# A change to a kernel

A Trainium2 kernel in raw Bass. Each change is traced through the code before it is run; then its result is given, and at the end why.

## The inputs

From the reference program:

~~~python
kernel_name = 'mk_seq_postln_d1_jaxref_r4_cf3726'
_drawn_inputs = setup_inputs
def setup_inputs(seed: int=0):
    np.random.seed(seed)
    _w = jnp.asarray
    def _L0_attn_setup():
        import jax, jax.numpy as jnp
        import numpy as np
        import math
        D_MODEL = 256
        N_HEADS = 16
        D_HEAD = D_MODEL // N_HEADS
        key = jax.random.key(seed)
        k1, k2, k3 = jax.random.split(key, 3)
        x = jax.random.normal(k1, (4, 512, D_MODEL), dtype=jnp.float32)
        s = 1.0 / math.sqrt(D_MODEL)
        W_qkv = jax.random.uniform(k2, (3 * D_MODEL, D_MODEL), jnp.float32, -s, s)
        W_proj = jax.random.uniform(k3, (D_MODEL, D_MODEL), jnp.float32, -s, s)
        return {'x': x, 'W_qkv': W_qkv, 'W_proj': W_proj}
    _L0_attn_in = _L0_attn_setup()
    def _L0_ffn_setup():
        import jax, jax.numpy as jnp
        import numpy as np
        DIM = 256
        HIDDEN = 768
        SCALE = 1.0 / 127.0
        def _dequant(w_int, dtype):
            return w_int.astype(dtype) * jnp.asarray(SCALE, dtype)
        key = jax.random.key(seed)
        k_x, k_g, k_u, k_d = jax.random.split(key, 4)
        x = jax.random.normal(k_x, (4, 512, DIM), dtype=jnp.float32)
        w_gate = jax.random.randint(k_g, (HIDDEN, DIM), -127, 128, dtype=jnp.int32)
        w_up = jax.random.randint(k_u, (HIDDEN, DIM), -127, 128, dtype=jnp.int32)
        w_down = jax.random.randint(k_d, (DIM, HIDDEN), -127, 128, dtype=jnp.int32)
        return {'x': x, 'w_gate': w_gate, 'w_up': w_up, 'w_down': w_down}
    _L0_ffn_in = _L0_ffn_setup()
    _d = {'L0_attn_x': _L0_attn_in['x'], 'L0_attn_W_qkv': _L0_attn_in['W_qkv'], 'L0_attn_W_proj': _L0_attn_in['W_proj'], 'L0_ffn_w_gate': _L0_ffn_in['w_gate'], 'L0_ffn_w_up': _L0_ffn_in['w_up'], 'L0_ffn_w_down': _L0_ffn_in['w_down']}
    _x0 = _d['L0_attn_x']
    _d['L0_attn_x'] = jax.random.normal(jax.random.fold_in(jax.random.key(seed), 1), (8, 1024, 256), dtype=_x0.dtype)
    del _x0
    return _d
def setup_inputs(seed=0):
    import zlib
    import numpy as np
    out = dict(_drawn_inputs(seed))
    spreads = {}
    factors = {}
    for name, (base, spread) in spreads.items():
        noise = np.random.default_rng([zlib.crc32(name.encode()), seed]).standard_normal(out[name].shape)
        drawn = base * np.exp(spread * noise) if base else spread * noise
        out[name] = jnp.asarray(drawn.astype(out[name].dtype))
    for name, factor in factors.items():
        out[name] = (out[name] * factor).astype(out[name].dtype)
    return out
~~~

## The kernel

This version passes the check below. Parts that the changes do not touch are left out, as marked.

~~~python
from contextlib import ExitStack
import concourse.bass as bass
from concourse import mybir
F32 = mybir.dt.float32
BF16 = mybir.dt.bfloat16
F16 = mybir.dt.float16
I32 = mybir.dt.int32
ALU = mybir.AluOpType
ACT = mybir.ActivationFunctionType
AX = mybir.AxisListType
RING = 3
def attention_order(groups, slots, diagonal, units, weights):
# ... lines 13 to 21 stand in the diff
    ns, nu, hg = len(slots), len(units), 4
    mx = nu
    pe = act = dve = pool = o_free = 0
# ... lines 25 to 39 stand in the diff
            could.append((max(bank[banks % 3], rows[st // hg // ns]), "st"))
        if pv in ready:
            could.append((max(ready[pv], o_free if slots[pv % ns][1] == 0 else 0), "pv"))
        best = None
        for avail, kind in could:
# ... lines 45 to 55 left out
        _, start, what = best
# ... lines 57 to 74 left out
        if what == "mT":
# ... lines 76 to 80 left out
            turned, banks = turned + 1, banks + 1
        elif what == "max":
            g, u = divmod(mx, nu)
            cols, masked, heads = units[u]
# ... lines 85 to 88 left out
            mx, pairs = mx + 1, pairs + 1
# ... lines 90 to 92 left out
        elif what == "wt":
# ... lines 94 to 97 left out
            turned_w, pairs = turned_w + 1, pairs + 1
        elif what == "pv":
            pe += PV[0] + slots[pv % ns][2] * PV[1]
            pv_end[pv] = pe
            g, s = divmod(pv, ns)
            order.append(("pv", g, s))
            pv += 1
            if s == ns - 1 or slots[s + 1][0] != slots[s][0]:
# ... lines 106 to 119 stand in the diff
    P = 128
    B, T, D = x.shape
    HID = w_gate.shape[0]
    H = 16
    DH = D // H
    NTOK = B * T
    CH = 512
    NCH = NTOK // CH
    TILES = CH // P
    KC = D // P
    HC = HID // P
    QT = T // P
    HG = 4
    NG = H // HG
    GROUPS = B * NG
# ... lines 135 to 139 left out
    PAIRS = [(HI, HI), (HI, LO), (LO, HI)]
# ... lines 141 to 146 left out
    HQ = QT // 2
    slots = [(0, kt, HQ - kt) for kt in range(HQ)]
# ... lines 149 to 158 left out
    NU = len(max_units)
    def unit_cols(unit):
        return min(QT // 2, unit[1] + 1 - QT // 2 * unit[2])
    def on_diagonal(unit):
        return unit[1] // (QT // 2) == unit[2]
    HALF_END = [HQ - 1, NS - 1]
    xf = x.rearrange("b t d -> (b t) d")
    of = out.rearrange("b t d -> (b t) d")
    x_tiles = xf.rearrange("(c p) d -> p c d", p=P)
# ... lines 168 to 176 stand in the diff
        def sem(name):
            return ctx.enter_context(nc.semaphore(name))
        ps = ctx.enter_context(nc.psum_tensor("ps", [P, 8, 512], F32))
        ident = sb("ident", [P, P], F32)
# ... lines 181 to 202 left out
        x1_hi_rows = sb("x1_hi_rows", [P, TILES, D], F16)
        x1_lo_rows = sb("x1_lo_rows", [P, TILES, D], F16)
        x1_hi = sb("x1_hi", [P, KC, CH], F16)
        x1_lo = sb("x1_lo", [P, KC, CH], F16)
        x_rows = [x1_hi_rows, x1_lo_rows]
        x_t = [[x1_hi, x1_lo], [sb("x_t_hi", [P, KC, CH], F16), sb("x_t_lo", [P, KC, CH], F16)]]
        parts = [[sb(f"parts{par}{m}", [P, 2, CH], F16) for m in range(4)] for par in range(2)]
        v_sb = [sb(f"v_sb{i}", [P, TILES, D], F32) for i in range(2)]
        wproj_n = sb("wproj_n", [P, KC, D], F32)
        wgate_b = sb("wgate_b", [P, HC, D], BF16)
        wup_b = sb("wup_b", [P, HC, D], BF16)
        wdown_b = sb("wdown_b", [P, KC, HID], BF16)
        x1 = [sb(f"x1_{i}", [P, TILES, D], F32) for i in range(2)]
        stats = sb("stats", [P, 2, TILES, 6], F32)
        mean_var = sb("mean_var", [P, 2, TILES, 2], F32)
        var_eps = sb("var_eps", [P, 2, TILES], F32)
        rstd = sb("rstd", [P, 2, TILES], F32)
        with ExitStack() as early:
            def sb_early(name, shape, dt):
                return early.enter_context(nc.sbuf_tensor(name, shape, dt))
# ... lines 223 to 226 left out
        with ExitStack() as middle:
            def sb_middle(name, shape, dt):
                return middle.enter_context(nc.sbuf_tensor(name, shape, dt))
            q_stack = [sb_middle(f"q_stack{i}", [P, HG // 2, T], F16) for i in range(4)]
            v_flat = [sb_middle(f"v_flat{i}", [P, QT, HG * DH], F32) for i in range(2)]
            k_stack = [sb_middle(f"k_stack{i}", [P, HG // 2, T], F16) for i in range(4)]
            unit_rows = sb_middle("unit_rows", [2, HG // 2, T], F16)
            v_ones = [sb_middle(f"v_ones{i}", [P, QT, HG, 32], F32) for i in range(2)]
            probs = [sb_middle(f"probs{i}", [P, HG, CH], F32) for i in range(RING)]
# ... lines 236 to 246 stand in the diff
        h_lo = sb("h_lo", [P, HC, CH], F16)
        z_sb = [sb(f"z_sb{i}", [P, TILES, D], F32) for i in range(2)]
        w_loaded = {n: sem(f"w_loaded_{n}") for n in ("qkv", "proj", "gate", "up", "down")}
# ... lines 250 to 281 left out
        s_ready = sem("s_ready")
        s_free = sem("s_free")
# ... lines 284 to 286 left out
        max_rows_loaded = sem("max_rows_loaded")
        st_ready = sem("st_ready")
        exp_done = sem("exp_done")
# ... lines 290 to 300 stand in the diff
        rstd_done = [sem("rstd1_done"), sem("rstd2_done")]
        x1_ready = sem("x1_ready")
        x1_hi_split = sem("x1_hi_split")
        x1_lo_split = sem("x1_lo_split")
        x1t_ready = [sem("x1t_hi_ready"), sem("x1t_lo_ready")]
        x1_done = [sem("x1_hi_done"), sem("x1_lo_done")]
# ... lines 307 to 324 left out
        for kc in range(KC):
# ... lines 326 to 328 left out
        for kc in range(KC):
# ... lines 330 to 335 left out
        for hc in range(0, HC, 2):
# ... lines 337 to 341 left out
        late_units = [u for u in units if u[0] != "qkv"]
# ... lines 343 to 349 left out
        def tile_cols(t):
            return slice(t * P, (t + 1) * P)
# ... lines 352 to 368 stand in the diff
        def qkv_bank(c, n):
            return 4 + (6 * c + n) % 4
        BANK_USES = GROUPS * (NE + 1)
        block = ctx.enter_context(nc.Block())
        @block.sync
        def _(sp):
            sp.dma_start(wqkv_n[:], w_qkv.rearrange("(r p) d -> p r d", p=P)).then_inc(w_loaded["qkv"], 16)
            for c in range(4):
                sp.dma_start(x_sb[c][:], x_tiles[:, c * TILES:(c + 1) * TILES, :]).then_inc(x_loaded[c], 16)
            sp.dma_start(wproj_n[:], w_proj.rearrange("(r p) d -> p r d", p=P)).then_inc(w_loaded["proj"], 16)
            sp.dma_start(wgate_n[:], w_gate.rearrange("(r p) d -> p r d", p=P)).then_inc(w_loaded["gate"], 16)
            sp.dma_start(wup_n[:], w_up.rearrange("(r p) d -> p r d", p=P)).then_inc(w_loaded["up"], 16)
            sp.dma_start(wdown_n[:], w_down.rearrange("(r p) d -> p r d", p=P)).then_inc(w_loaded["down"], 16)
            def load_stacks(n, blocks=range(len(PAIRS))):
                b, g = divmod(n, NG)
                for r in blocks:
                    pair = PAIRS[r]
                    for which, stack in ((0, q_stack), (1, k_stack)):
                        src = qk_dram[which, pair[which], g * HG * DH:(g + 1) * HG * DH, b * T:(b + 1) * T]
                        by_side = src.rearrange("(p i r) t -> i r p t", p=HG // 2, i=2)
                        for i in range(2):
                            row = i * SIDE + r * DH
                            sp.dma_start(stack[g][row:row + DH, :, :], by_side[i]).then_inc(stack_loaded[g], 16)
# ... lines 392 to 411 left out
            def chunk_a(c):
                if c + 4 < NCH:
                    sp.wait_ge(x_lo_split, c + 1)
                    sp.dma_start(x_sb[c % 4][:], x_tiles[:, (c + 4) * TILES:(c + 5) * TILES, :]
                                 ).then_inc(x_loaded[c % 4], 16)
                for m in range(4):
                    sp.wait_ge(qk_bank_free, 4 * c + 4 + m + 1)
# ... lines 419 to 425 left out
                sp.wait_ge(v_copied[0], c + 2)
                sp.wait_ge(v_copied[1], c + 2)
                sp.dma_start(v_tiles[:, c * TILES:(c + 1) * TILES, :], v_sb[c % 2][:]).then_inc(v_stored[c % 2], 16)
            def load_max_rows(n):
                sp.wait_ge(exp_done, 3 + bank_use["mT", n] + 1)
                for part in range(2):
                    for i in range(2):
                        row = i * SIDE + ROWS + part
                        sp.dma_start(q_stack[n % NG][row:row + 1, :, :].rearrange("r p (t c) -> r (p t) c", c=P),
                                     max_rows[part * NM + i * HG // 2 * QT:part * NM + (i + 1) * HG // 2 * QT, :]
# ... lines 436 to 458 stand in the diff
                    if step[1] == 0:
                        for par in range(2):
                            for m in range(4):
                                sp.wait_ge(parts_stored[par][m], 16 * (NCH // 2 + 1))
                            sp.wait_ge(v_stored[par], 16 * (NCH // 2 + 1))
                    sp.wait_ge(pv_done, RING + NS * (step[1] + 1))
                    load_stacks(step[1] + NG)
# ... lines 466 to 473 stand in the diff
            def store_out(c, par):
                sp.wait_ge(out_ready, c + 1)
                sp.dma_start(out_tiles[:, bass.ds(c * TILES, TILES), :], z_sb[par][:]).then_inc(out_stored[par], 16)
# ... lines 477 to 482 stand in the diff
            load_behind(NCH - 3, 1)
            for c in range(NCH - 4, NCH):
                store_out(c, c % 2)
            for par in range(2):
                sp.wait_ge(out_stored[par], 16 * (NCH // 2 + 1))
        @block.gpsimd
        def _(pool):
            pool.memset(ident[:], 0.0).then_inc(consts_ready, 1)
# ... lines 491 to 499 left out
            pool.tensor_copy(ident_bf[:], ident[:]).then_inc(consts_ready, 1)
            pool.tensor_copy(ident_f16[:], ident[:]).then_inc(consts_ready, 1)
# ... lines 502 to 521 left out
            for i in range(2):
                pool.memset(v_ones[i][:, :, :, DH:32], 1.0).then_inc(preset, 1)
# ... lines 524 to 534 left out
            def expand_v(n):
# ... lines 536 to 538 left out
                pool.tensor_copy(v_ones[n % 2][:, :, :, 0:DH],
                                 v_flat[n % 2][:].rearrange("p t (j d) -> p t j d", j=HG)).then_inc(v_expanded, 1)
            def mask(n, s):
                pool.wait_ge(exp_done, 3 + bank_use["st", n, s, HG - 1] + 1)
# ... lines 543 to 554 stand in the diff
                            inverse_deviation(0, ln1_step, 0)
            pool.sem_inc(h_lo_done, 3)
            def chunk_c(c, has_prev, has_next):
                for hc in range(HC):
                    if hc == 2 and has_next:
                        inverse_deviation(0, ln1_step, c + 1)
# ... lines 561 to 566 stand in the diff
            for c in range(1, NCH - 1):
                chunk_c(c, True, True)
            chunk_c(NCH - 1, True, False)
            inverse_deviation(1, ln2_step, NCH - 1)
        @block.scalar
        def _(act):
            act.sem_inc(xt_copied[0], 1)
            act.sem_inc(v_copied[0], 1)
            act.sem_inc(v_copied[1], 1)
            for m in range(4):
                for par in range(2):
                    act.sem_inc(parts_stored[par][m], 16)
# ... lines 579 to 598 left out
            def chunk_a(c):
# ... lines 600 to 608 left out
                for k in range(2):
                    act.wait_ge(v_ready, 2 * c + 4 + k + 1)
                    act.copy(v_sb[c % 2][:, 2 * k:2 * k + 2, :].rearrange("p t d -> p (t d)"),
                             ps[:, qkv_bank(c, 4 + k), :]).then_inc(v_copied[k], 1)
# ... lines 613 to 618 left out
            split_x_hi(1)
            for c in range(NCH):
# ... lines 621 to 626 stand in the diff
            scale_of_batch = act.alloc_register("scale_of_batch")
            act.wait_ge(scale_ready, B)
            def exponential(step):
                _, n, s, j = step
                w = slots[s][2] * P
                use = bank_use[step]
                act.wait_ge(st_ready, HG * (NS * n + s) + j + 1)
                if j == 0:
                    act.wait_ge(pv_done, NS * n + s + 1)
                act.activation(probs[(NS * n + s) % RING][:, j, 0:w], ps[:, 4 + use % 3, 0:w], ACT.Exp,
# ... lines 637 to 648 stand in the diff
                        act.reg_load(scale_of_batch, exp_scale[0:1, step[1] // NG:step[1] // NG + 1].bitcast(I32))
                    exponential(step)
                elif step[0] == "oC":
                    copy_o(*step[1:])
                elif step[0] == "mT":
# ... lines 654 to 661 stand in the diff
            def x1_high(c):
                act.wait_ge(x1t_ready[0], c + 1)
                act.copy(x1_hi[:], bank_f16(0)).then_inc(x1_done[0], 1)
            def chunk_c(c, par, has_next):
                for hc in range(HC + 1):
                    if hc < HC:
                        act.wait_ge(gate_ready, HC * c + hc + 1)
                        act.wait_ge(h_done, HC * c + hc + 1)
                        act.activation(silu[hc % 2][:], ps[:, 4 + 2 * (hc % 2), :], ACT.Silu,
                                       scale=W_SCALE).then_inc(silu_done, 1)
                    if hc == HC - 1 and has_next:
                        split_x1(c + 1, 1 - par)
                    if hc >= 1:
                        if hc == 1:
                            act.wait_ge(down_ready, 2 * c + 2)
                        act.wait_ge(h_done, HC * c + 2 + hc)
# ... lines 678 to 689 stand in the diff
        @block.vector
        def _(dve):
# ... lines 692 to 699 left out
            dve.sem_inc(xt_copied[1], 1)
            dve.sem_inc(qk_bank_free, 4)
            dve.sem_inc(s_free, 2)
            for par in range(2):
                dve.sem_inc(v_stored[par], 16)
            def split_x_lo(c):
# ... lines 706 to 708 left out
                dve.scalar_tensor_tensor(out=x_rows[LO][:], in0=x_sb[c % 4][:], scalar=x_scale[:, c // 2:c // 2 + 1],
                                         in1=x_rows[HI][:], op0=ALU.mult, op1=ALU.subtract).then_inc(x_lo_split, 1)
# ... lines 711 to 743 left out
            def row_maxima(step):
                use = pair_use[step]
                p, qt, half = unit = max_units[step[2]]
# ... lines 747 to 794 left out
            dve.tensor_scalar(w_scale[:], w_scale[:], 2.0, None, ALU.mult).then_inc(w_scale_step, 1)
# ... lines 796 to 802 left out
            split_w_lo(3)
            x_maximum(2)
# ... lines 805 to 831 stand in the diff
                                         in1=x_sb[par][:, 2 * k:2 * k + 2, :].rearrange("p t d -> p (t d)"),
                                         op0=ALU.mult, op1=ALU.add).then_inc(y_done, 1)
            def ln_stats(ln, step, c, buf, tiles):
                for t in tiles:
                    last = dve.bn_stats(stats[:, ln, t, :], buf[:, t, :])
                if TILES - 1 in tiles:
                    last.then_inc(step, 1)
            def ln_variance(ln, step, c):
                dve.wait_ge(step, 3 * c + 1)
                dve.sem_inc(dve_passed, 1)
                for t in range(TILES):
                    last = dve.bn_aggr(mean_var[:, ln, t, :], stats[:, ln, t, :])
                last.then_inc(step, 1)
                dve.wait_ge(step, 3 * c + 2)
                dve.tensor_scalar(var_eps[:, ln, :], mean_var[:, ln, :, 1], EPS, None, ALU.add).then_inc(step, 1)
            def ln_apply(ln, c, buf, done):
                dve.wait_ge(rstd_done[ln], c + 1)
                for t in range(TILES):
                    last = dve.tensor_scalar(buf[:, t, :], buf[:, t, :], mean_var[:, ln, t, 0:1],
                                             rstd[:, ln, t:t + 1], ALU.subtract, ALU.mult)
                last.then_inc(done, 1)
            for step in order:
                if step[0] == "max":
# ... lines 855 to 869 stand in the diff
                    ln_stats(0, ln1_step, 0, x1[0], range(TILES))
                    ln_variance(0, ln1_step, 0)
                    ln_apply(0, 0, x1[0], x1_ready)
            dve.sem_inc(h_done, 2)
            dve.sem_inc(z_done, 2)
            for par in range(2):
                dve.sem_inc(out_stored[par], 16)
            def z_banks(c, i, par):
                for k in range(2):
# ... lines 879 to 881 left out
                    dve.scalar_tensor_tensor(out=z_sb[par][:, 2 * k:2 * k + 2, :].rearrange("p t d -> p (t d)"),
                                             in0=ps[:, 2 + k, :], scalar=2.0 * W_SCALE,
                                             in1=x1[par][:, 2 * k:2 * k + 2, :].rearrange("p t d -> p (t d)"),
                                             op0=ALU.mult, op1=ALU.add).then_inc(z_done, 1)
# ... lines 886 to 888 left out
            def x1_low(c):
                dve.wait_ge(x1t_ready[1], c + 1)
                dve.tensor_copy(x1_lo[:], bank_f16(1)).then_inc(x1_done[1], 1)
            def hidden(c, hc):
                dve.wait_ge(silu_done, HC * c + hc + 1)
                dve.wait_ge(up_ready, HC * c + hc + 1)
# ... lines 895 to 901 stand in the diff
                hidden(c, 0)
                if has_next:
                    y_bank(n, ni, npar, 0)
                    y_bank(n, ni, npar, 1)
                hidden(c, 1)
                if has_next:
                    dve.wait_ge(y_done, 2 * n + 2)
                    ln_stats(0, ln1_step, n, x1[npar], range(TILES))
                    ln_variance(0, ln1_step, n)
                hidden(c, 2)
                hidden(c, 3)
                if has_next:
                    ln_apply(0, n, x1[npar], x1_ready)
                hidden(c, 4)
                hidden(c, 5)
                if has_next:
                    split_x1(n, npar)
                if has_prev:
                    dve.wait_ge(z_done, 2 * c + 2)
                    ln_stats(1, ln2_step, c - 1, z_sb[npar], range(TILES))
                    ln_variance(1, ln2_step, c - 1)
                if has_next:
# ... lines 924 to 940 stand in the diff
            ln_variance(1, ln2_step, NCH - 1)
            ln_apply(1, NCH - 1, z_sb[1], out_ready)
        @block.tensor
        def _(pe):
            def turn_weights(unit, b, ready):
                name, tiles, dst = unit
                for n, tile in enumerate(tiles):
                    last = pe.transpose(unit_bank(unit, b)[:, tile_cols(n)], tile,
                                        ident_bf[:] if name in casts else ident[:])
                last.then_inc(ready, 1)
# ... lines 951 to 954 left out
            pe.sem_inc(v_ready, 4)
            def turn_x(c):
                for part, split in ((HI, x_hi_split), (LO, x_lo_split)):
                    pe.wait_ge(split, c + 1)
                    pe.wait_ge(xt_copied[part], c + 1)
                    for kc in range(KC):
                        for t in range(TILES):
                            last = pe.transpose(bank_f16(part)[:, kc, tile_cols(t)],
# ... lines 963 to 970 left out
            def queries_or_keys(c, m):
                wait_for_bank(c, m)
                for kc in range(KC):
                    for w, part in ((HI, HI), (HI, LO), (LO, HI)):
                        last = pe.matmul(ps[:, qkv_bank(c, m), :], wqkv_t[w][:, kc, m * P:(m + 1) * P], x_t[c % 2][part][:, kc, :],
# ... lines 976 to 978 left out
            def scores_for_max(step):
                use = pair_use[step]
# ... lines 981 to 986 left out
                for p, c0 in ((0, 0), (1, CH // 2)) if p is None else ((p, 0),):
                    for i in range(2):
                        rows = slice(i * SIDE, i * SIDE + ROWS)
                        last = pe.matmul(ps[:, 2 * pair_of(use) + i, c0:c0 + w], q_stack[g][rows, p, tile_cols(qt)],
                                         k_stack[g][rows, p, half * CH:half * CH + w], start=True,
                                         stop=not on_diagonal(unit))
                    for h, cols in ((0, P), (1, SIDE)) if on_diagonal(unit) else ():
                        for i in range(2):
                            last = pe.matmul(ps[:, 2 * pair_of(use) + i, c0 + w - cols:c0 + w], one_of_half[sides[i], h, :],
                                             above[sides[i], i * SIDE:i * SIDE + cols], start=False, stop=h == 1)
                last.then_inc(s_ready, 1)
            def chunk_a(c):
# ... lines 999 to 1010 left out
                for k in range(2):
                    wait_for_bank(c, 4 + k)
                    for t in (2 * k, 2 * k + 1):
                        for kc in range(KC):
                            for part, w in ((HI, HI), (HI, LO), (LO, HI)):
                                last = pe.matmul(ps[:, qkv_bank(c, 4 + k), (t % 2) * D:(t % 2 + 1) * D],
# ... lines 1017 to 1039 left out
            def scores(step):
                _, n, s, j = step
                use = bank_use[step]
                half, kt, w = slots[s]
# ... lines 1044 to 1046 left out
                pe.wait_ge(exp_done, use + 1)
# ... lines 1048 to 1050 left out
                pe.matmul(ps[:, 4 + use % 3, 0:w * P], k_stack[n % NG][rows, p, tile_cols(kt)],
                          q_stack[n % NG][rows, p, q0:q0 + w * P], start=True, stop=True).then_inc(st_ready, 1)
            def values(n, s):
                half, kt, w = slots[s]
# ... lines 1055 to 1059 left out
                if kt == 0:
                    pe.wait_ge(o_copied, 1 + 2 * n + half)
                if s in diagonal:
                    pe.wait_ge(masked, ND * n + diagonal.index(s) + 1)
                else:
                    pe.wait_ge(exp_done, 3 + bank_use["st", n, s, HG - 1] + 1)
                for j in range(HG):
# ... lines 1067 to 1082 stand in the diff
                pe.wait_ge(w_loaded[name], 16)
                if name in casts:
# ... lines 1085 to 1105 stand in the diff
            for step in order:
                if step[0] == "st":
                    scores(step)
                elif step[0] == "pv":
                    values(*step[1:])
                elif step[0] == "max":
                    scores_for_max(step)
                elif step[0] == "mT":
# ... lines 1114 to 1125 stand in the diff
            pe.wait_ge(o_copied, 1 + 2 * GROUPS)
            pe.sem_inc(down_ready, 2)
            def turn_x1(c, part):
                rows, split = ((x1_hi_rows, x1_hi_split), (x1_lo_rows, x1_lo_split))[part]
                pe.wait_ge(split, c + 1)
                for kc in range(KC):
                    for t in range(TILES):
# ... lines 1133 to 1139 stand in the diff
                    if hc == 1 and has_next:
                        pe.wait_ge(z_done, 2 * c + 2)
                        project(c + 1)
                    pe.wait_ge(h_done, HC * c + hc + 1)
                    for w, bank, ready in ((wgate_t, 4, gate_ready), (wup_t, 5, up_ready)):
                        for kc in range(KC):
                            for part in (x1_hi, x1_lo):
                                last = pe.matmul(ps[:, bank + 2 * (hc % 2), :], w[:, kc, hc * P:(hc + 1) * P], part[:, kc, :],
                                                 start=kc == 0 and part is x1_hi, stop=kc == KC - 1 and part is x1_lo)
                        last.then_inc(ready, 1)
                if has_next:
                    pe.wait_ge(y_done, 2 * c + 4)
# ... lines 1152 to 1159 stand in the diff
                            last = pe.matmul(ps[:, 2 + t // 2, (t % 2) * D:(t % 2 + 1) * D], part[:, hc, tile_cols(t)],
                                             wdown_t[:, hc, :], start=hc == 0 and part is h_hi and t % 2 == 0,
                                             stop=hc == HC - 1 and part is h_lo, skip_group_check=True)
                        if hc == HC - 1 and t % 2:
# ... lines 1164 to 1176 stand in the diff
    import concourse.bacc as _bacc
    from concourse import mybir as _mybir
    from concourse.bass_utils import run_bass_kernel_spmd as _run
    nc = _bacc.Bacc("TRN2", target_bir_lowering=False, num_devices=1)
    arrays, args = {}, []
    for name in _INS:
        a = _np.ascontiguousarray(inputs[name])
        arrays[f"in_{name}"] = a
        args.append(nc.dram_tensor(f"in_{name}", a.shape, _mybir.dt.from_np(a.dtype), kind="ExternalInput").ap())
# ... lines 1186 to 1189 left out
~~~

## The check

Each version is built for the chip and then run in the instruction-level simulator with its race detector on. The run must end, and the outputs must be finite and agree with the reference within bounds. A version can fail by a data race, a semaphore race, a deadlock, NaN or inf, wrong values, a read of memory that it has not written, or a refusal by the build. The simulator fills memory that was never written with NaN and refuses most reads of bytes that still belong to an earlier tile.

## Change 1, to the kernel above

~~~diff
--- before.py
+++ after.py
@@ -13,9 +13,9 @@
     COLS, ISSUE = 54, 8
     EXP, EXP_END, PE_ACT, ACT_PE = (60, 107), 110, 200, 50
     MAX, MAX_END, PE_DVE, DVE_PE = (65, 134), 85, 200, 58
-    MASKS, PV, TURN = 90, (145, 214), 440
+    MASKS, PV = 90, (145, 214)
     CAUSAL, ACT_POOL, POOL_PE = 594, 200, 100
-    COPY, COPY_ROWS, SPLIT, NORMALISE = 478, 170, 800, 650
+    COPY, COPY_ROWS, SPLIT = 478, 170, 800
     ROWS_MOVED, WEIGHT = 2700, (350, 450)
     KEEP_ACT, KEEP_DVE, KEEP_PV, KEEP_TURN, FULL, WHOLE = 1000, 1000, 600, 500, 3000, 20000
     LAG_MAX, GROUPS_AHEAD = 1.5, 2
@@ -25,15 +25,13 @@
     half_free, bank, pair = [0, 0], [0, 0, 0], [0, 0]
     banks = pairs = st = pv = turned = turned_w = 0
     rows, parts, ready, pv_end = {}, {0: 0}, {}, {}
-    order, turns = [], []
-    while pv < groups * ns or turns:
+    order = []
+    while pv < groups * ns or turned_w < weights:
         could = []
         if turned in parts:
             could.append((max(bank[banks % 3], parts[turned]), "mT"))
         if mx == groups * nu and turned_w < weights:
             could.append((pair[pairs % 2], "wt"))
-        if turns and (turns[0][:2] != (groups - 2, 1) or turned_w == weights):
-            could.append((max(turns[0][2], pair[pairs % 2]), "oT"))
         if mx < groups * nu and mx // nu <= pv // ns + GROUPS_AHEAD:
             could.append((pair[pairs % 2], "max"))
         if st < groups * ns * hg and st // hg < pv + RING and st // hg // ns in rows:
@@ -106,14 +104,6 @@
                 act = max(act, pe + PE_ACT) + COPY
                 o_free = act + EXP_END + ACT_PE
                 order.append(("oC", g, slots[s][0]))
-                turns.append((g, slots[s][0], o_free))
-        else:
-            g, half, _ = turns.pop(0)
-            pe += TURN
-            dve = max(dve, pe + PE_DVE) + NORMALISE
-            pair[pairs % 2] = dve + MAX_END + DVE_PE
-            pairs += 1
-            order.append(("oT", g, half))
         half_free = [pe, pe]
     return order
 def block_kernel(nc, x, w_qkv, w_proj, w_gate, w_up, w_down, out):
@@ -168,9 +158,10 @@
     out_tiles = of.rearrange("(c p) d -> p c d", p=P)
     qk_dram = nc.dram_tensor("qk_parts", [2, 2, D, NTOK], F16, kind="Internal").ap()
     v_dram = nc.dram_tensor("v_rows", [NTOK, D], F32, kind="Internal").ap()
-    a_dram = nc.dram_tensor("attn_rows", [NTOK, D], F32, kind="Internal").ap()
+    a_dram = nc.dram_tensor("attn_t", [H * 32, NTOK], F32, kind="Internal").ap()
     v_tiles = v_dram.rearrange("(c p) d -> p c d", p=P)
-    a_tiles = a_dram.rearrange("(c p) d -> p c d", p=P)
+    a_heads = a_dram.rearrange("(h e) t -> h e t", e=32)
+    r_dram = nc.dram_tensor("attn_recips", [H, NTOK], F32, kind="Internal").ap()
     with ExitStack() as ctx:
         def sb(name, shape, dt):
             return ctx.enter_context(nc.sbuf_tensor(name, shape, dt))
@@ -236,11 +227,10 @@
             row_max = sb_middle("row_max", [P, 2, 2, HG // 2, QT], F32)
             max_parts = sb_middle("max_parts", [P, 3, NM], F16)
             max_rows = sb_middle("max_rows", [3 * NM, P], F16)
-            o_sb = sb_middle("o_sb", [P, CH], F32)
-            recip = sb_middle("recip", [P, 2, HQ, HG], F32)
-            attn_sb = [sb_middle(f"attn_sb{i}", [P, HQ, HG, DH], F32) for i in range(2)]
-        a_sb = v_sb
-        a_t = sb("a_t", [P, KC, CH], F32)
+            o_sb = [sb_middle(f"o_sb{i}", [P, CH], F32) for i in range(2)]
+        a_t = [tile[:].rearrange("p t d -> p (t d)").rearrange("p (k c) -> p k c", k=KC) for tile in v_sb]
+        recips = [sb(f"recips{i}", [P, KC, CH], F32) for i in range(2)]
+        sums = [sb(f"sums{i}", [P, P], F32) for i in range(2)]
         silu = [sb(f"silu{i}", [P, CH], F32) for i in range(2)]
         h_sb = [sb(f"h_sb{i}", [P, CH], F32) for i in range(3)]
         h_hi = sb("h_hi", [P, HC, CH], F16)
@@ -290,11 +280,13 @@
         masked = sem("masked")
         pv_done = sem("pv_done")
         o_copied = sem("o_copied")
-        recip_done = sem("recip_done")
         attn_stored = [sem(f"attn_stored{i}") for i in range(2)]
         xa_loaded = [sem(f"xa_loaded{i}") for i in range(2)]
-        at_ready = sem("at_ready")
-        at_copied = [sem("at_copied_act"), sem("at_copied_dve")]
+        a_loaded = [sem(f"a_loaded{i}") for i in range(2)]
+        a_scaled = sem("a_scaled")
+        sums_loaded = [sem(f"sums_loaded{i}") for i in range(2)]
+        recip_done = sem("recip_done")
+        recip_stored = [sem(f"recip_stored{i}") for i in range(2)]
         proj_ready = sem("proj_ready")
         y_done = sem("y_done")
         ln1_step = sem("ln1_step")
@@ -352,17 +344,19 @@
         order = attention_order(GROUPS, slots, diagonal,
                                 [(unit_cols(u), on_diagonal(u), HG if u[0] is None else 2) for u in max_units],
                                 len(late_units))
-        after = order.index(("oT", GROUPS - 2, 1)) + 1
-        order.insert(after, ("aT",))
+        after = order.index(("wt", len(late_units) - 1))
         for part in range(2):
             for _ in range(2):
                 after = next(k for k in range(after + 1, len(order)) if order[k][0] == "pv")
             order.insert(after + 1, ("pj", part))
         assert order.index(("pj", 1)) < order.index(("pv", GROUPS - 1, HQ + QT // 2))
+        for b in range(B - 1):
+            for kind, half in (("rl", 0), ("rc", 1)):
+                order.insert(order.index(("oC", NG * (b + 1), half)) + 1, (kind, b))
         bank_use = {step: n for n, step in enumerate(s for s in order if s[0] in ("st", "mT"))}
         pair_use = {("max", 0, u): u for u in range(NU)}
-        pair_use.update({step: NU + n for n, step in enumerate(s for s in order if s[0] in ("max", "oT", "wt"))})
-        PAIR_USES = GROUPS * (NU + 2) + len(late_units)
+        pair_use.update({step: NU + n for n, step in enumerate(s for s in order if s[0] in ("max", "wt"))})
+        PAIR_USES = GROUPS * NU + len(late_units)
         FIRST_MAXIMA = {5 + k: (2 * k, 2 * k + 1) for k in range(NU // 2)}
         def pair_of(use):
             return 1 if use < NU else use % 2
@@ -436,23 +430,41 @@
                                      ).then_inc(max_rows_loaded, 16)
             def store_attn(n, half):
                 b, g = divmod(n, NG)
-                sp.wait_ge(s_free, 2 + pair_use["oT", n, half] + 1)
-                sp.dma_start(a_tiles[:, b * QT + half * HQ:b * QT + (half + 1) * HQ, g * HG * DH:(g + 1) * HG * DH],
-                             attn_sb[half][:].rearrange("p t j d -> p t (j d)")).then_inc(attn_stored[half], 16)
+                sp.wait_ge(o_copied, 1 + 2 * n + half + 1)
+                sp.dma_start(a_dram[g * P:(g + 1) * P, b * T + half * CH:b * T + (half + 1) * CH],
+                             o_sb[half][:]).then_inc(attn_stored[half], 16)
             for c in range(NCH):
                 chunk_a(c)
             def load_xa(c, par):
                 sp.dma_start(x_sb[par][:], x_tiles[:, bass.ds(c * TILES, TILES), :]).then_inc(xa_loaded[par], 16)
-                sp.dma_start(a_sb[par][:], a_tiles[:, bass.ds(c * TILES, TILES), :]).then_inc(xa_loaded[par], 16)
+                sp.wait_ge(recip_stored[c // 2 % 2], 16 * (c // 4 + 1))
+                for kc in range(KC):
+                    heads, cols = slice(kc * H // KC, (kc + 1) * H // KC), slice(c * CH, (c + 1) * CH)
+                    sp.dma_start(a_t[par][:, kc, :], a_heads[heads, 0:DH, cols]).then_inc(a_loaded[par], 16)
+                    sp.dma_start(recips[par][:, kc, :], r_dram[heads, cols].unsqueeze(1).to_broadcast([H // KC, DH, CH])
+                                 ).then_inc(a_loaded[par], 16)
+            def load_sums(b):
+                for half in range(2):
+                    sp.wait_ge(attn_stored[half], 16 * NG * (b + 1) + 16)
+                if b > 1:
+                    sp.wait_ge(recip_stored[b % 2], 16 * (b // 2))
+                sp.dma_start(sums[b % 2][:], a_heads[:, DH, b * T:(b + 1) * T].rearrange("h (t c) -> h t c", c=P)
+                             ).then_inc(sums_loaded[b % 2], 16)
+            def store_recips(b):
+                sp.wait_ge(recip_done, b + 1)
+                sp.dma_start(r_dram[:, b * T:(b + 1) * T].rearrange("h (t c) -> h t c", c=P), sums[b % 2][:]
+                             ).then_inc(recip_stored[b % 2], 16)
             for step in order:
                 if step[0] == "mT":
                     load_max_rows(step[1])
-                elif step[0] == "oT":
+                elif step[0] == "oC":
                     n, half = step[1:]
                     store_attn(n, half)
-                    if (n, half) == (NG, 1):
-                        for k in range(2):
-                            sp.wait_ge(attn_stored[k], 16 * (NG + 1))
+                elif step[0] == "rl":
+                    load_sums(step[1])
+                elif step[0] == "rc":
+                    store_recips(step[1])
+                    if step[1] == 1:
                         load_xa(0, 0)
                         load_xa(1, 1)
                 elif step[0] == "pv" and step[2] == NS - 1 and step[1] + NG < GROUPS:
@@ -466,8 +478,7 @@
                 elif step[0] == "pv" and step[2] == 1 and step[1] + 2 < GROUPS:
                     sp.wait_ge(v_expanded, step[1] + 1)
                     load_v(step[1] + 2)
-            for half in range(2):
-                sp.wait_ge(attn_stored[half], 16 * (GROUPS + 1))
+            load_sums(B - 1)
             def load_behind(c, par):
                 sp.wait_ge(y_done, 2 * c + 2)
                 load_xa(c + 2, par)
@@ -477,6 +488,8 @@
             load_behind(0, 0)
             for i in range(0, PAIRS_C):
                 load_behind(2 * i + 1, 1)
+                if i == 0:
+                    store_recips(B - 1)
                 store_out(2 * i, 0)
                 load_behind(2 * i + 2, 0)
                 store_out(2 * i + 1, 1)
@@ -543,12 +556,17 @@
                 tile = probs[(NS * n + s) % RING][:, :, 0:P]
                 pool.affine_select(out=tile, in_=tile, compare_op=ALU.is_ge, fill=0.0, base=0,
                                    pattern=[[0, HG], [1, P]], channel_multiplier=-1).then_inc(masked, 1)
+            def scale_attn(c):
+                pool.wait_ge(a_loaded[c % 2], 64 * (c // 2 + 1))
+                pool.tensor_tensor(a_t[c % 2], a_t[c % 2], recips[c % 2][:], ALU.mult).then_inc(a_scaled, 1)
             expand_v(0)
             for step in order:
                 if step[0] == "st" and step[3] == HG - 1 and step[2] in diagonal:
                     n, s = step[1:3]
                     mask(n, s)
                     if s == HQ - 1:
+                        if n in (2 * NG, 3 * NG):
+                            scale_attn(n // NG - 2)
                         if n < GROUPS - 1:
                             expand_v(n + 1)
                         else:
@@ -561,6 +579,8 @@
                     pool.wait_ge(h_hi_done, HC * c + hc + 1)
                     pool.tensor_tensor(h_lo[:, hc, :], h_sb[hc % 3][:], h_hi[:, hc, :],
                                        ALU.subtract).then_inc(h_lo_done, 1)
+                if c + 2 < NCH:
+                    scale_attn(c + 2)
                 if has_prev:
                     inverse_deviation(1, ln2_step, c - 1)
             chunk_c(0, False, True)
@@ -621,6 +641,8 @@
                 chunk_a(c)
             act.sem_inc(exp_done, 3)
             act.sem_inc(o_copied, 1)
+            for half in range(2):
+                act.sem_inc(attn_stored[half], 16)
             def copy_max_rows(turned, bank):
                 act.wait_ge(max_turned, turned)
                 act.copy(max_rows[:], bank_flat16(bank)[0:3 * NM, 0:P]).then_inc(exp_done, 1)
@@ -637,12 +659,8 @@
                                scale=scale_of_batch).then_inc(exp_done, 1)
             def copy_o(n, half):
                 act.wait_ge(pv_done, RING + NS * n + HALF_END[half] + 1)
-                act.wait_ge(recip_done, 2 * n + half + 1)
-                act.copy(o_sb[:], ps[:, 7, :]).then_inc(o_copied, 1)
-            def copy_at(c):
-                act.wait_ge(at_ready, 2 * c + 1)
-                act.wait_ge(proj_ready, 2 * c + 2)
-                act.copy(a_t[:, 0, :], ps[:, 0, :]).then_inc(at_copied[0], 1)
+                act.wait_ge(attn_stored[half], 16 * n + 16)
+                act.copy(o_sb[half][:], ps[:, 7, :]).then_inc(o_copied, 1)
             for step in order:
                 if step[0] == "st":
                     if step[1] % NG == 0 and step[2:] == (0, 0):
@@ -654,8 +672,6 @@
                     if step[1]:
                         act.wait_ge(max_rows_loaded, 64 * step[1])
                     copy_max_rows(step[1] + 1, 4 + bank_use[step] % 3)
-                elif step[0] == "aT":
-                    copy_at(0)
             def split_x1(c, par):
                 act.wait_ge(x1_ready, c + 1)
                 act.copy(x1_hi_rows[:], x1[par][:]).then_inc(x1_hi_split, 1)
@@ -678,12 +694,10 @@
                         act.copy(h_hi[:, hc - 1, :], h_sb[(hc - 1) % 3][:]).then_inc(h_hi_done, 1)
             split_x1(0, 0)
             x1_high(0)
-            copy_at(1)
             for i in range(0, PAIRS_LOOPED):
                 for par in range(2):
                     chunk_c(2 * i + par, par, True)
                     x1_high(2 * i + par + 1)
-                    copy_at(2 * i + par + 2)
             chunk_c(NCH - 2, 0, True)
             x1_high(NCH - 1)
             chunk_c(NCH - 1, 1, False)
@@ -805,27 +819,12 @@
             split_x_lo(1)
             for c in range(NCH):
                 chunk_a(c)
-            dve.sem_inc(recip_done, 1)
-            for half in range(2):
-                dve.sem_inc(attn_stored[half], 16)
-            def normalise(step):
-                use = pair_use[step]
-                _, n, half = step
-                turned = ps[:, 2 * (use % 2), :].rearrange("p (t j e) -> p t j e", t=HQ, j=HG)
-                dve.wait_ge(s_ready, use + 1)
-                dve.reciprocal(recip[:, half], turned[:, :, :, DH]).then_inc(recip_done, 1)
-                dve.wait_ge(recip_done, 1 + 2 * n + half + 1)
-                dve.wait_ge(attn_stored[half], 16 * n + 16)
-                dve.tensor_tensor(attn_sb[half][:], turned[:, :, :, 0:DH],
-                                  recip[:, half].unsqueeze(3).to_broadcast([P, HQ, HG, DH]),
-                                  ALU.mult).then_inc(s_free, 1)
-            def copy_at(c):
-                dve.wait_ge(at_ready, 2 * c + 2)
-                dve.wait_ge(proj_ready, 2 * c + 2)
-                dve.tensor_copy(a_t[:, 1, :], ps[:, 1, :]).then_inc(at_copied[1], 1)
+            def invert_sums(b):
+                dve.wait_ge(sums_loaded[b % 2], 16 * (b // 2 + 1))
+                dve.reciprocal(sums[b % 2][:], sums[b % 2][:]).then_inc(recip_done, 1)
             def y_bank(c, i, par, k):
                 if k == 0:
-                    dve.wait_ge(xa_loaded[par], 32 * i + 32)
+                    dve.wait_ge(xa_loaded[par], 16 * i + 16)
                 dve.wait_ge(proj_ready, 2 * c + 2 + k + 1)
                 dve.scalar_tensor_tensor(out=x1[par][:, 2 * k:2 * k + 2, :].rearrange("p t d -> p (t d)"),
                                          in0=ps[:, 2 + k, :], scalar=v_scale[:, c // 2:c // 2 + 1],
@@ -855,15 +854,14 @@
                     row_maxima(step)
                     if step[2] == NU - 1:
                         split_max(step[1])
-                elif step[0] == "oT":
-                    normalise(step)
                 elif step[0] == "wt":
                     use = pair_use[step]
                     dve.wait_ge(s_ready, use + 1)
                     dve.tensor_copy(late_units[step[1]][2],
                                     unit_bank(late_units[step[1]], 2 * (use % 2))).then_inc(s_free, 1)
-                elif step[0] == "aT":
-                    copy_at(0)
+                elif step[0] == "rc":
+                    invert_sums(step[1])
+                elif step == ("pj", 1):
                     y_bank(0, 0, 0, 0)
                     y_bank(0, 0, 0, 1)
                     dve.wait_ge(y_done, 2)
@@ -895,7 +893,7 @@
                 dve.wait_ge(h_lo_done, HC * c + hc + 1)
                 dve.scalar_tensor_tensor(out=h_sb[hc % 3][:], in0=ps[:, 5 + 2 * (hc % 2), :], scalar=0.5 * W_SCALE,
                                          in1=silu[hc % 2][:], op0=ALU.mult, op1=ALU.mult).then_inc(h_done, 1)
-            def chunk_c(c, i, par, has_prev, has_next, has_third):
+            def chunk_c(c, i, par, has_prev, has_next):
                 n, ni, npar = c + 1, i + par, 1 - par
                 if has_prev:
                     z_banks(c - 1, i + par - 1, npar)
@@ -924,17 +922,15 @@
                     x1_low(n)
                 if has_prev:
                     ln_apply(1, c - 1, z_sb[npar], out_ready)
-                if has_third:
-                    copy_at(c + 2)
             split_x1(0, 0)
             x1_low(0)
-            copy_at(1)
-            chunk_c(0, 0, 0, False, True, True)
+            chunk_c(0, 0, 0, False, True)
+            invert_sums(B - 1)
             for i in range(0, PAIRS_C):
-                chunk_c(2 * i + 1, i, 1, True, True, True)
-                chunk_c(2 * i + 2, i + 1, 0, True, True, True)
+                chunk_c(2 * i + 1, i, 1, True, True)
+                chunk_c(2 * i + 2, i + 1, 0, True, True)
             for c in range(NCH - 3, NCH):
-                chunk_c(c, c // 2, c % 2, True, c < NCH - 1, c < NCH - 2)
+                chunk_c(c, c // 2, c % 2, True, c < NCH - 1)
             z_banks(NCH - 1, PAIRS_LOOPED, 1)
             dve.wait_ge(z_done, 2 * NCH + 2)
             ln_stats(1, ln2_step, NCH - 1, z_sb[1], range(TILES))
@@ -1067,16 +1063,6 @@
                     last = pe.matmul(ps[32 * j:32 * j + 32, 7, c0:c0 + w * P], v_ones[n % 2][:, kt, j, :],
                                      probs[(NS * n + s) % RING][:, j, 0:w * P], start=kt == 0, stop=s == HALF_END[half])
                 last.then_inc(pv_done, 1)
-            def turn_o(step):
-                _, n, half = step
-                use = pair_use[step]
-                pe.wait_ge(o_copied, 1 + 2 * n + half + 1)
-                pe.wait_ge(s_free, use + 1)
-                if n == GROUPS - 1:
-                    pe.wait_ge(y_done, 2)
-                for t in range(HQ):
-                    last = pe.transpose(ps[:, 2 * (use % 2), tile_cols(t)], o_sb[:, tile_cols(t)], ident[:])
-                last.then_inc(s_ready, 1)
             def turn_late_weights(step):
                 name = late_units[step[1]][0]
                 use = pair_use[step]
@@ -1085,21 +1071,11 @@
                     pe.wait_ge(w_cast, casts[name])
                 pe.wait_ge(s_free, use + 1)
                 turn_weights(late_units[step[1]], 2 * (use % 2), s_ready)
-            def turn_attn(c, i, par, first=False):
-                pe.wait_ge(xa_loaded[par], 32 * i + 32)
-                if not first:
-                    pe.wait_ge(x1_done[0], c)
-                    pe.wait_ge(x1_done[1], c)
-                for kc in range(KC):
-                    for t in range(TILES):
-                        last = pe.transpose(ps[:, kc, tile_cols(t)], a_sb[par][:, t, kc * P:(kc + 1) * P], ident[:])
-                    last.then_inc(at_ready, 1)
             def project(c, tiles=range(TILES)):
-                pe.wait_ge(at_copied[0], c + 1)
-                pe.wait_ge(at_copied[1], c + 1)
+                pe.wait_ge(a_scaled, c + 1)
                 for t in tiles:
                     for kc in range(KC):
-                        last = pe.matmul(ps[:, 2 + t // 2, (t % 2) * D:(t % 2 + 1) * D], a_t[:, kc, tile_cols(t)],
+                        last = pe.matmul(ps[:, 2 + t // 2, (t % 2) * D:(t % 2 + 1) * D], a_t[c % 2][:, kc, tile_cols(t)],
                                          wproj_t[:, kc, :], start=kc == 0, stop=kc == KC - 1)
                     if t % 2:
                         last.then_inc(proj_ready, 1)
@@ -1114,12 +1090,9 @@
                     turn_max(step)
                 elif step[0] == "wt":
                     turn_late_weights(step)
-                elif step[0] == "oT":
-                    turn_o(step)
-                elif step[0] == "aT":
-                    pe.wait_ge(s_free, 2 + pair_use["oT", GROUPS - 2, 1] + 1)
-                    turn_attn(0, 0, 0, first=True)
                 elif step[0] == "pj":
+                    if step[1] == 0:
+                        pe.wait_ge(s_free, 2 + PAIR_USES)
                     project(0, (0, 1) if step[1] == 0 else (2, 3))
             pe.wait_ge(s_free, 2 + PAIR_USES)
             pe.wait_ge(exp_done, 3 + BANK_USES)
@@ -1133,7 +1106,7 @@
                         last = pe.transpose(bank_f16(part)[:, kc, tile_cols(t)], rows[:, t, kc * P:(kc + 1) * P],
                                             ident_f16[:])
                 last.then_inc(x1t_ready[part], 1)
-            def chunk_c(c, i, par, has_next, has_third):
+            def chunk_c(c, has_next):
                 for part in range(2):
                     pe.wait_ge(x1_done[part], c + 1)
                 for hc in range(HC):
@@ -1152,8 +1125,6 @@
                 for hc in range(HC):
                     if hc in (TURN_HI, TURN_LO) and has_next:
                         turn_x1(c + 1, (TURN_HI, TURN_LO).index(hc))
-                    if hc == 5 and has_third:
-                        turn_attn(c + 2, i + 1, par)
                     pe.wait_ge(h_lo_done, HC * c + 3 + hc + 1)
                     for t in range(TILES):
                         for part in (h_hi, h_lo):
@@ -1164,13 +1135,12 @@
                             last.then_inc(down_ready, 1)
             turn_x1(0, 0)
             turn_x1(0, 1)
-            turn_attn(1, 0, 1)
-            chunk_c(0, 0, 0, True, True)
+            chunk_c(0, True)
             for i in range(0, PAIRS_C):
-                chunk_c(2 * i + 1, i, 1, True, True)
-                chunk_c(2 * i + 2, i + 1, 0, True, True)
+                chunk_c(2 * i + 1, True)
+                chunk_c(2 * i + 2, True)
             for c in range(NCH - 3, NCH):
-                chunk_c(c, c // 2, c % 2, c < NCH - 1, c < NCH - 2)
+                chunk_c(c, c < NCH - 1)
 _INS = ["L0_attn_x", "L0_attn_W_qkv", "L0_attn_W_proj", "L0_ffn_w_gate", "L0_ffn_w_up", "L0_ffn_w_down"]
 def kernel(**inputs):
     import numpy as _np
~~~

### Trace

1. The hunks, in order.
   - `attention_order`: drops `TURN`, `NORMALISE`, `turns` and the "oT" steps. The loop now runs until `pv` reaches `groups * ns` and `turned_w` reaches `weights`.
   - DRAM: `a_dram` becomes `[H*32, NTOK]`, `a_heads` is its view, and `r_dram` is new.
   - SBUF: `o_sb` becomes two buffers, `a_t` becomes views of `v_sb`, `recips` and `sums` are new. `recip`, `attn_sb` and the old `a_t` go.
   - Semaphores: adds `a_loaded`, `a_scaled`, `sums_loaded`, `recip_stored`; drops `at_ready`, `at_copied`.
   - Order edits: "pj" is placed after the last "wt", and "rl"/"rc" after `oC(NG*(b+1), 0/1)`. `pair_use` loses "oT".
   - SP: new `store_attn`, `load_xa`, `load_sums`, `store_recips`.
   - Pool: `scale_attn` inside the mask loop and inside `chunk_c`.
   - ACT: `copy_o` writes `o_sb[half]`; `copy_at` goes.
   - DVE: `invert_sums` replaces `normalise`.
   - PE: `turn_o` and `turn_attn` go; `project` reads `a_t[c % 2]`.

2. Sizes. `x` is (8, 1024, 256), so B=8, T=1024, D=256, NTOK=8192, NCH=16, TILES=4, KC=2, QT=8, HQ=4, NG=4, GROUPS=32. Half 0 has slots 0..3. The assert on slot `HQ + QT // 2` = 8 places the kt=4 slot of half 1 there, which gives half 1 slots 4..11 and NS=12.

3. SBUF per partition. Old buffers: `o_sb` 2048, `recip` 128, `attn_sb` 2048, `a_t` 4096, together 8320 bytes. New: `o_sb` 4096, `recips` 8192, `sums` 1024, together 13312. Growth is 4992 bytes. The full total cannot be formed, because many allocations are left out. No refusal follows from the printed lines.

4. Operand legality. `scale_attn` has GpSimd multiply three SBUF operands, with no PSUM operand. `copy_o` is a ScalarE read of bank 7 and an fp32 write to SBUF. `invert_sums` is VectorE on SBUF. The loads into `a_t[par][:, kc, :]` put 8*16*512 source elements into 128*512. The DMA in `load_max_rows` likewise pairs a `[1, 16, 128]` view with 16 rows of 128, so differing ranks of equal size are accepted there.

5. `attn_stored`: could a wait be met by the wrong DMA? ACT starts each at 16, and each group adds 16. `copy_o(n, half)` waits for `16 * n + 16` before writing `o_sb[half]`, and SP issues store n only after `o_copied` counts that copy. So store n is never issued while store n-1 of that half is incomplete. `load_sums(0)` waits for 16*4+16 = 80, met by groups 0..3, even though store (4, 0) is already in flight. Closed by the wait in `copy_o`.

6. Sum rows. `values` writes 32 partitions per head from `v_ones`, whose columns DH..31 are preset to 1.0. Row DH of each head is therefore the denominator, and `a_heads[:, DH, ...]` picks 16 heads by 8 tiles = 128 rows. After the reciprocal, `store_recips` returns the same layout. `recip_done` reaches b+1 in DVE order. Values and counts agree.

7. `v_sb` reuse. `load_xa(0, 0)` overwrites `v_sb[0]` through `a_t[0]`. SP has earlier waited for `v_stored[par]` at 16*(16//2+1) = 144, on the group-0 "pv" branch. That wait covers all the V stores.

8. Where do the first two attention chunks get loaded? On SP:
   `elif step[0] == "rc": store_recips(step[1]); if step[1] == 1: load_xa(0, 0); load_xa(1, 1)`.
   The ("rc", 1) step is inserted directly after `order.index(("oC", NG * (b + 1), half))` with b=1, half=1, which is ("oC", 8, 1). `load_xa` increments `a_loaded[par]` by 16 for each of 2*KC = 4 DMAs, 64 in total. The semaphore is new, and no printed line presets it.

9. Where does Pool wait for chunk 0? In its loop over `order`, at ("st", 8, 3, 3), it runs `mask(8, 3)`. Then, since s == HQ-1 and 8 is in `(2 * NG, 3 * NG)`, it calls `scale_attn(8 // 4 - 2)` = `scale_attn(0)`, which does `pool.wait_ge(a_loaded[0], 64)`. Can SP reach its load while Pool stands there?

10. SP's side. Before ("rc", 1) it must pass `store_attn(8, 1)`, which waits for `o_copied >= 1 + 16 + 1 + 1` = 19. `o_copied` starts at 1 and adds 1 per copy, so 19 needs 18 copies, groups 0..8 with both halves. The last of them is `copy_o(8, 1)`.

11. ACT's side. `copy_o(8, 1)` waits for `pv_done >= RING + 12*8 + 11 + 1` = 111, which is the completion of `values(8, 11)`. PE issues its "pv" steps in order, so slot 8 of group 8 has to run first.

12. PE's side. `values` has `if s in diagonal: pe.wait_ge(masked, ND * n + diagonal.index(s) + 1)`. The exact list `diagonal` is in a left-out line. Half 1 covers query tiles 4..7 against key tiles 4..7 as well, and causal attention needs a triangular mask on those four tiles. The only printed probability mask is `affine_select` on columns 0:P of a slot, and it is issued by Pool. So slots 8..11 are diagonal, and their masks for group 8 come from Pool steps ("st", 8, 8..11, 3).

13. Could those masks be issued earlier? Pool's program is one stream: ("st", 8, 8, 3) comes after ("st", 8, 3, 3) in `order`, since `st` counts upward. Pool sits at the wait of step 9 before reaching it. The cycle is Pool `scale_attn(0)` → SP `load_xa(0, 0)` → `o_copied` 19 → `pv_done` 111 → `masked` for (8, 8) → Pool. No other printed increment breaks it. `expand_v(9)` is also behind the same wait.

14. Group 12 for comparison: `scale_attn(1)` at (12, 3) needs only the loads issued after ("oC", 8, 1), four groups earlier. That one would be satisfiable. The chunk 0 call is the one that stands before its own load.

15. Earlier "rl"/"rc" steps: ("rl", 0) follows oC(4, 0) and needs stores of groups 0..3. ("rc", 0) follows oC(4, 1), with DVE's `invert_sums(0)` waiting on `sums_loaded[0]` = 16, already issued by SP. No cycle arises there, so the run should get as far as group 8.

16. "pj" placement: both parts need "pv" steps after the last "wt", and the assert checks the second. The simulated schedule cannot be evaluated fully because its cost lines are left out. A build failure here is possible but not indicated.

17. Weighing: the counts for the stores, sums and V reuse close. The wait in `scale_attn(0)` at group 8 does not, and it depends on no timing. The forecast is a run that stops in group 8 with Pool, PE, ACT and SP waiting on one another.

Verdict before the run: it deadlocks (chance of passing: 3 in 100).

### Result

The version read memory that it had not written, or went out of bounds.

~~~text
RuntimeError: Attempt to read data for sbuf tensor q_stack2 (id: 65) accessed memory that's potentially conflicting with
  - sums0 (line 167, 
~~~

## Trying a fix

The message is cut after `sums0 (line 167,`; it says `q_stack2` shares bytes with `sums0`. Change 1 allocates `recips` and `sums` through `sb` after the `middle` stack closes, so they reuse its addresses. If they start at its base, `recips` takes 2 * 4096 bytes over `q_stack0` and `q_stack1`, and `sums0` the next 512, in `q_stack2`. Stacks for group 6 are loaded after group 2; ("rl", 0) then writes `sums0` in group 4, while attention still needs `q_stack2`. `recips` is filled at ("rc", 1), equally early. Both need storage outside `middle`, so they belong beside `rstd`; inside `middle` they would end too soon. Steps 9 to 13 also hold: `scale_attn(0)` in group 8 precedes its own load, so the calls move to groups 12 and 16.

~~~diff
--- before.py
+++ after.py
@@ -209,4 +209,6 @@
         var_eps = sb("var_eps", [P, 2, TILES], F32)
         rstd = sb("rstd", [P, 2, TILES], F32)
+        recips = [sb(f"recips{i}", [P, KC, CH], F32) for i in range(2)]
+        sums = [sb(f"sums{i}", [P, P], F32) for i in range(2)]
         with ExitStack() as early:
             def sb_early(name, shape, dt):
@@ -230,6 +232,4 @@
             o_sb = [sb_middle(f"o_sb{i}", [P, CH], F32) for i in range(2)]
         a_t = [tile[:].rearrange("p t d -> p (t d)").rearrange("p (k c) -> p k c", k=KC) for tile in v_sb]
-        recips = [sb(f"recips{i}", [P, KC, CH], F32) for i in range(2)]
-        sums = [sb(f"sums{i}", [P, P], F32) for i in range(2)]
         silu = [sb(f"silu{i}", [P, CH], F32) for i in range(2)]
         h_sb = [sb(f"h_sb{i}", [P, CH], F32) for i in range(3)]
@@ -566,6 +566,6 @@
                     mask(n, s)
                     if s == HQ - 1:
-                        if n in (2 * NG, 3 * NG):
-                            scale_attn(n // NG - 2)
+                        if n in (3 * NG, 4 * NG):
+                            scale_attn(n // NG - 3)
                         if n < GROUPS - 1:
                             expand_v(n + 1)
~~~

`recips` and `sums` no longer share bytes with the attention buffers, and Pool first waits for `a_loaded` in group 12, after the loads behind ("oC", 8, 1). Both scalings still precede the projection. The peak during attention grows by 9216 bytes per partition; the printed buffers leave room, though left-out allocations prevent an exact total. `silu` and its followers move onto other attention buffers, but are first written after those are finished. A later race remains the main risk. Chance of passing: 82 in 100.

The patched version passed the check.

The run confirms that the three hunks together end the refusal and leave a version that passes (not run on a chip). The move of the calls was not tested alone; its cycle rests on `diagonal`, in a left-out line. "equally early" is inexact: `recips` is filled after ("oC", 8, 1), four groups later than `sums0`. The patch cures the overlap, giving up the shared space and scaling at group 8.

## Why change 1 failed

A scope that has closed in the code frees its addresses for later allocations, while the program may still be using them; the code's scopes and the checker's stated refusal give the rule. The old `a_t` stood in the same place safely: its first write followed ("oT", GROUPS - 2, 1), in group 30, while `q_stack0`, whose 4096 bytes it took, is last used in group 28.

A chip would be harmed: with that placement, the DMA replaces query values (not run).

The trace in hindsight. The forecast was wrong. Step 3 went wrong: it put `recips` and `sums` (9216 bytes) into a net growth of 4992 bytes and asked only whether space sufficed, never whose bytes they took. Comparing the first write of `sums`, after ("oC", 4, 0), with the later reads of `q_stack` would have shown the fault. Step 15's conclusion that the run should get as far as group 8 is therefore not borne out, and step 6 checked the sums' values without their address.

The cycle of steps 9 to 13 holds in the code, given that `diagonal` (in a left-out line) includes slots 8 to 11. It comes later in the program than the reported fault, and no run showed it. The patched version lacks it: the calls now stand at groups 12 and 16, after ("oC", 8, 1).

To carry over. When a change adds a buffer after a closed allocation scope, check that its first write is ordered after the last read or write of each buffer of that scope whose bytes it takes, instead of adding up only the bytes.
